# A change to a kernel

A Trainium2 kernel in raw Bass. Each change is traced through the code before it is run; then its result is given, and at the end why.

## The inputs

From the reference program:

~~~python
kernel_name = 'mk_xattn_ffn_d2_seqx_r8_d1ad93'
~~~

The reference program's inputs, by name, type and shape:

~~~text
x: float32 [4, 256, 256]
ctx_1024: float32 [4, 256, 128]
mask_BxS2_bf1: bool [4, 256]
L0_xattn_in_proj_w: float32 [256, 128]
L0_xattn_conv_w: float32 [256, 4]
L0_xattn_conv_b: float32 [256]
L0_xattn_x_proj_w: float32 [40, 256]
L0_xattn_dt_proj_w: float32 [256, 8]
L0_xattn_dt_proj_b: float32 [256]
L0_xattn_A_log: float32 [256, 16]
L0_xattn_D: float32 [256]
L0_ffn_gate_w: float32 [32, 256]
L0_ffn_w_gate_proj: float32 [32, 96, 256]
L0_ffn_w_up_proj: float32 [32, 96, 256]
L0_ffn_w_down_proj: float32 [32, 256, 96]
L1_xattn_Wq: float32 [256, 2048]
L1_xattn_Wk: float32 [128, 1024]
L1_xattn_Wv: float32 [128, 1024]
L1_xattn_Wo: float32 [2048, 256]
L1_ffn_centroids: float32 [16, 256]
L1_ffn_gate_bias: float32 [16]
L1_ffn_wg_s: float32 [256, 256]
L1_ffn_wu_s: float32 [256, 256]
L1_ffn_wd_s: float32 [256, 256]
L1_ffn_wg: float32 [16, 256, 128]
L1_ffn_wu: float32 [16, 256, 128]
L1_ffn_wd: float32 [16, 128, 256]
~~~

## The kernel

This version passes the check below. Parts that the changes do not touch are left out, as marked.

~~~python
from contextlib import ExitStack
import concourse.bass as bass
from concourse import mybir
F32 = mybir.dt.float32
F32R = mybir.dt.float32r
U8 = mybir.dt.uint8
ALU = mybir.AluOpType
ACT = mybir.ActivationFunctionType
AX_X = mybir.AxisListType.X
P = 128
BATCHES, SEQ, WIDTH = 4, 256, 256
TOKENS = BATCHES * SEQ
CHUNKS = TOKENS // P
HALVES = 2
HT = TOKENS // HALVES
HC = CHUNKS // HALVES
HB = BATCHES // HALVES
WH = WIDTH // P
CTX = 128
DI, DS, DC, DR = 256, 16, 4, 8
EH = DI // P
# ... lines 22 to 28 left out
HEADS, KV_HEADS, HD = 16, 8, 128
# ... lines 30 to 39 left out
SPLIT, MORE_SPLIT = 4, 2
# ... lines 41 to 43 left out
WHOLE, PLAIN = 4, 14
PAUSED = (8, 12)
EARLY_ROUTES = 2
LOG_CAP = 60.0
FOLD_RAW = 5
# ... lines 49 to 51 left out
PAIRS = (BLOCKS + 1) // 2
# ... lines 53 to 64 left out
        self.engine, self.sem, self.passed = engine, sem, {}
    def wait_ge(self, name, count):
        if count > self.passed.get(name, 0):
            self.engine.wait_ge(self.sem(name), count)
            self.passed[name] = count
class Chain:
    def __init__(self, waits, name):
        self.waits, self.name, self.count = waits, name, 0
    def step(self, instruction):
        self.count += 1
        instruction.then_inc(self.waits.sem(self.name), 1)
    def settle(self):
        self.waits.wait_ge(self.name, self.count)
# ... lines 78 to 81 left out
def build(nc, x, ctx_t, key_mask, in_proj_t, ssm_small, x_proj_t, dt_proj_t, gate_t, centroids_t, gate_bias,
          ffn0_w, attn_proj_w, attn_out_w, ffn1_w, out):
    stack = ExitStack()
    with stack:
        sem = Signals(nc, stack)
        top, region_of = [(nc.sbuf_base + 63) // 64 * 64], {}
        def place(name, shape, dtype=F32):
            size = 1
            for n in shape[1:]:
                size *= n
            size *= 1 if dtype == U8 else 4
            t = nc.alloc_sbuf_tensor_at(name, shape, dtype, offset=top[0])
            region_of[name] = top[0]
            top[0] += (size + 31) // 32 * 32
            return t
        def split_pair(name, shape):
            return (place(name + "_hi", shape, F32R), place(name + "_lo", shape, F32R))
        identity = place("identity", [P, P])
        x_tok = place("x_tok", [P, CHUNKS, WIDTH])
        ctx_sb = place("ctx_sb", [P, TOKENS])
        in_proj_sb = place("in_proj_sb", [P, DI])
        small_sb = place("small_sb", [P, EH, DC + 3 + DS])
        x_proj_sb = place("x_proj_sb", [P, EH, DR + 2 * DS])
        dt_proj_sb = place("dt_proj_sb", [DR, DI])
        decay = place("decay", [P, EH, DS])
# ... lines 107 to 122 left out
        xt_whole = place("xt_whole", [P, WH, HT])
        acc_sb = place("acc_sb", [P, WH, HT])
        logits = place("logits", [P, HC, E0])
# ... lines 126 to 136 left out
        top[0] = region_of["hidden0_hi"]
        fold_raw = [place(f"fold_raw{i}", [P, PIECE + WO_PIECE]) for i in range(2)]
        assert top[0] <= region_of["route_bc0"]
        top[0] = region_of["xt_hi0"]
        fold_raw += [place(f"fold_raw{i}", [P, PIECE + WO_PIECE]) for i in range(2, FOLD_RAW)]
        assert top[0] <= region_of["xt_whole"]
        top[0] = region_of["route_bc0"]
        fold_t = [place(f"fold_t{i}", [P, PIECE]) for i in range(2)]
        assert top[0] <= end
        top[0] = region_of["w2_hi"]
        fold_sb = [place(f"fold_sb{i}", [P, 2 * WO_PIECE]) for i in range(2)]
        assert top[0] <= region_of["gated0"]
        top[0] = region_of["gated0"]
        ones = place("ones", [P, P])
        dt_row = place("dt_row", [1, DI])
        assert top[0] <= region_of["hidden0_hi"]
# ... lines 153 to 158 stand in the diff
            w_whole.append(place(f"w_whole{i}", [P, PIECE]))
        hidden_whole = []
        for i in range(len(hidden_split)):
            top[0] = region_of[f"hidden{i}_hi"]
            hidden_whole.append(place(f"hidden_whole{i}", [P, HT]))
        top[0] = end
        shared_region = top[0]
        u_sb = place("u_sb", [P, HALVES, EH, HT])
        delta = place("delta", [P, HALVES, EH, HT])
        delta_u = place("delta_u", [P, HALVES, EH, HT])
        z_gate = place("z_gate", [P, CHUNKS, WIDTH])
        x_dbl = place("x_dbl", [DR + 2 * DS, TOKENS])
# ... lines 171 to 188 left out
        top[0] = shared_region
# ... lines 190 to 201 left out
        top[0] = region_of["gated0"]
        q_split = [split_pair(f"q_t{i}", [P, HT]) for i in range(4)]
        assert top[0] <= shared_region
        top[0] = (nc.sbuf_usable_end - 4 * E1 * PIECE) // 32 * 32
# ... lines 206 to 208 left out
        top[0] = region_of["experts"]
        experts_lo = place("experts_lo", [P, E1 * 3, WIDTH], F32R)
        top[0] = region_of["route_bc3"] + 4 * HT - 4 * E1 * 2 * WIDTH
# ... lines 212 to 214 left out
        top[0] = region_of["xt_whole"]
        nothing = place("nothing", [P, WIDTH])
        every = place("every", [P, P])
        earlier = place("earlier", [P, P])
# ... lines 219 to 231 left out
        top[0] = region_of["in_proj_sb"]
        sel_sums = place("sel_sums", [P, HC, E1])
        assert top[0] <= region_of["small_sb"]
        top[0] = attention_end
        slots_in = [place(f"slots_in{i}", [P, 2, WIDTH]) for i in range(3)]
        assert top[0] <= region_of["experts"]
        top[0] = region_of["ctx_hi"]
# ... lines 239 to 243 left out
        top[0] = region_of["mask_bias"]
# ... lines 245 to 247 left out
        top[0] = region_of["scores0"]
        slots_lo = [place(f"slots_lo{i}", [P, WH, 2 * P], F32R) for i in range(2)]
        back = [place(f"back{i}", [P, WIDTH]) for i in range(TOP1 * HC)]
# ... lines 251 to 253 left out
        top[0] = region_of["slots_out2"] + 4 * 2 * WIDTH
        shared_gated.append(place("shared_gated1", [P, HT]))
        assert top[0] <= region_of["scores0"]
        top[0] = region_of["w_raw0"]
# ... lines 258 to 260 left out
        top[0] = max(attention_end, experts_end)
        assert max(scan_end, top[0]) <= nc.sbuf_usable_end, (scan_end, top[0], nc.sbuf_usable_end)
        banks = stack.enter_context(nc.psum_tensor("bank", [P, 8, 512], F32))
        bank = [banks[:, i, :] for i in range(8)]
# ... lines 265 to 274 left out
        conv_w = [small_sb[:, :, j] for j in range(DC)]
        conv_b, skip_d, dt_bias = (small_sb[:, :, DC + j] for j in range(3))
# ... lines 277 to 404 left out
                return ((3, 3), (3, 3), (3, 7), (4, 5))[u - U0]
            return 4 + 2 * (u % 2), 5 + 2 * (u % 2)
        def router_of(k):
# ... lines 408 to 415 stand in the diff
            folded += len(folds_at[n])
        FOLDED = folded
        fold_step = {k: n for n, some in folds_at.items() for k in some}
# ... lines 419 to 425 stand in the diff
            at = Waits(e, sem)
            held, misc_taken = {}, [0]
            def take(b, freed):
                if b in held:
                    at.wait_ge(*held[b])
                held[b] = freed
                return bank[b]
            def misc(key, freed, ring=(0, 1)):
# ... lines 434 to 460 stand in the diff
                ps = take(dt_bank(h, c), ("delta", 2 * h + c + 1))
                e.matmul(ps[:, :], dt_row[0:1, c * P:(c + 1) * P],
                         ones[0:1, :].unsqueeze(1).broadcast_to([1, HC, P]), start=True, stop=False)
            def y_sum(h, n):
                tile = read_out[3 if n < 0 else n % 4]
                at.wait_ge(*(("skip", h + 1) if n < 0 else ("read", h * DS + n + 1)))
                for b in range(HB):
                    ps = take(b, ("y_added", 2 * h + b + 1)) if n < 0 else bank[b]
                    for l in range(SEQ // P):
                        for c in range(EH):
# ... lines 471 to 510 left out
            def route_logits_whole():
                at.wait_ge("xt_whole", WH)
# ... lines 513 to 516 left out
                last.then_inc(sem("logits"), 1)
# ... lines 518 to 526 left out
                last.then_inc(sem("logits"), 1)
# ... lines 528 to 605 left out
            def spread_route(u):
                at.wait_ge("route_rows", 1)
                at.wait_ge("consts", 7)
# ... lines 609 to 611 left out
            def count_earlier(k, ring=(0, 1)):
                r = router_of(k)
                at.wait_ge("sel_sums", r - 1)
                at.wait_ge("consts", 17)
# ... lines 616 to 636 left out
            def fold_turn(g):
                raw = fold_raw[g % FOLD_RAW]
                at.wait_ge("consts", 3)
                at.wait_ge(f"ld_fold{g % FOLD_RAW}", 32 * (g // FOLD_RAW + 1))
                for k, (b, n) in enumerate(zip(fold_banks(2 * g), (4, 2))):
                    ps = take(b, ("fold_t", 2 * g + k + 1))
                    for j in range(n):
                        cut = slice((4 * k + j) * P, (4 * k + j + 1) * P)
                        last = e.transpose(ps[:, j * P:(j + 1) * P], raw[:, cut], identity[:, :])
                    last.then_inc(sem("fold_turn"), 1)
            def fold_multiply(g):
                raw, turned = fold_raw[g % FOLD_RAW], fold_t[g % 2]
                at.wait_ge("fold_t", 2 * g + 2)
                b, other = fold_banks(2 * g + 1)
                ps = take(b, ("fold_sb", 2 * g + 1))
                for j in range(GROUP * WH):
                    last = e.matmul(ps[:, j * P:(j + 1) * P], turned[:, j * P:(j + 1) * P], turned[:, 4 * P:5 * P],
                                    start=True, stop=True)
# ... lines 655 to 678 stand in the diff
                    fold(k)
            for k in range(FOLDED, FOLD_STEPS):
                fold(k)
# ... lines 682 to 892 left out
            down(U0 + 3)
        @block.scalar
        def _(e):
# ... lines 896 to 909 stand in the diff
            def activate_delta(h):
                for c in range(EH):
                    at.wait_ge("dt", 2 * h + c + 1)
                    e.activation(delta[:, h, c, :], bank[dt_bank(h, c)][:, :], ACT.Exp).then_inc(sem("dt_exp"), 1)
                    at.wait_ge("dt_exp", 2 * h + c + 1)
                    e.activation(delta[:, h, c, :], delta[:, h, c, :], ACT.Ln, bias=1.0).then_inc(sem("dt_log"), 1)
            def scan_decay(h, n):
                i = h * DS + n
                at.wait_ge("decay_ready", 2)
                at.wait_ge("delta", 2 * h + 2)
# ... lines 920 to 922 left out
                else:
                    at.wait_ge("consts", 12)
# ... lines 925 to 930 left out
                last.then_inc(sem("decay"), 1)
            def normalise_z(h):
                at.wait_ge("shift", h + 1)
                at.wait_ge(f"ld_x{h}", 16)
                for t in range(h * HC, (h + 1) * HC):
                    last = e.activation(z_gate[:, t, :], x_tok[:, t, :], ACT.Identity, bias=z_shift[:, t:t + 1],
                                        scale=rstd[h][:, t - h * HC:t - h * HC + 1])
                last.then_inc(sem("z_norm"), 1)
            def activate_z():
                for b in range(BATCHES):
                    at.wait_ge("z_turn", b + 1)
# ... lines 942 to 948 stand in the diff
                    at.wait_ge("u", 2 * h + c + 1)
                    last = e.activation(read_out[3][:, c, :], u_sb[:, h, c, :], ACT.Copy, scale=skip_d[:, c:c + 1])
                last.then_inc(sem("skip"), 1)
            def round_weights(p):
                if p >= PIECES or p < WHOLE:
                    return
                n = pieces[p].shape[-1]
                r = (p - WHOLE) % RAW
                at.wait_ge(f"ld_raw{r}", 16 * ((p - WHOLE) // RAW + 1))
                if split_slot[p] >= SPLIT:
                    at.wait_ge("y_added", HB)
                elif split_before[p] is None and split_slot[p] < 2:
                    at.wait_ge("down", 2 * split_slot[p] + 2)
                elif split_before[p] is None:
                    for i in range(2):
                        at.wait_ge(f"fold_stored{i}", 16 * KV_HEADS // 2)
# ... lines 965 to 977 left out
            def move_logits(k):
                r = router_of(k)
                n = E0 if r < 2 else E1
                at.wait_ge("logits", r + 1)
# ... lines 982 to 1004 left out
            def normalise_x(k, chunks=range(HC)):
                h = half_of(k)
                at.wait_ge("shift", HALVES + SCALAR_NORMS.index(k) + 1)
                at.wait_ge("x_turn", 2 * (k - 2))
                for j in chunks:
                    last = e.activation(x_norm[:, j, :], x_tok[:, h * HC + j, :], ACT.Identity,
                                        bias=x_shift[:, j:j + 1], scale=rstd[h][:, j:j + 1])
# ... lines 1012 to 1027 left out
            def activate_gate(u):
# ... lines 1029 to 1032 left out
                e.activation(gated_of(u)[:, :], bank[gate_up_banks(u)[0]][:, :], ACT.Silu).then_inc(sem("silu"), 1)
# ... lines 1034 to 1043 left out
                    copy(fold_t[g % 2][:, first:end], bank[b][:, 0:end - first], "fold_t")
            def fold_copy(g):
                at.wait_ge(f"fold_stored{g % 2}", 16 * (g // 2))
# ... lines 1047 to 1080 stand in the diff
                    copy_fold(k)
                if n >= DS - 2:
                    for k in range(2):
# ... lines 1084 to 1087 left out
            for k in range(FOLDED, FOLD_STEPS):
# ... lines 1089 to 1098 left out
            def keep_route(u):
                at.wait_ge("spread", u + 1)
                at.wait_ge("fold", 2 * KV_HEADS)
# ... lines 1102 to 1132 left out
            def round_projected(g, q):
                if g < GROUPS:
                    j = GROUP * g + q
                    at.wait_ge("q", j + 1)
                    at.wait_ge("scores", HB * (j - 3))
# ... lines 1138 to 1148 left out
            def soften(i):
                at.wait_ge("masked", 2 * i + 2)
                at.wait_ge("probs_turn", i - 2)
                for r in range(2):
                    last = e.activation(probs[i % 3][:, r, :], scores_sb[i % 2][:, r, :], ACT.Exp, scale=-1.0,
                                        bias=row_min[i % 2][:, r:r + 1], accum_out=row_sum[i % 3][:, r:r + 1])
# ... lines 1155 to 1254 left out
        def _(e):
            at = Waits(e, sem)
            own = Chain(at, "vector_chain")
            def flat2(t):
# ... lines 1259 to 1278 stand in the diff
                own.settle()
                for j in range(HC):
                    own.step(e.bn_aggr(mean_var[h][:, j, :], stats[h][:, j, :]))
                own.settle()
                e.tensor_scalar(rstd[h][:, :], mean_var[h][:, :, 1], LN_EPS, None, ALU.add).then_inc(sem("var"), 1)
            def normalise_x(k):
# ... lines 1285 to 1290 left out
                for j in range(HC):
                    last = e.tensor_scalar(x_norm[:, j, :], x_tok[:, h * HC + j, :], mean_var[h][:, j, 0:1],
                                           rstd[h][:, j:j + 1], ALU.subtract, ALU.mult)
                last.then_inc(sem("x_norm"), 1)
            def find_x_shift(k):
# ... lines 1296 to 1298 left out
                e.scalar_tensor_tensor(out=x_shift[:, :], in0=mean_var[h][:, :, 0], scalar=-1.0, in1=rstd[h][:, :],
                                       op0=ALU.mult, op1=ALU.mult).then_inc(sem("shift"), 1)
            def find_z_shift(h):
# ... lines 1302 to 1323 stand in the diff
                e.tensor_tensor(drive[i % 2][:, :, :], delta_u[:, h, :, :],
                                b_rows[i % 3][:, :].unsqueeze(1).broadcast_to([P, EH, HT]),
                                ALU.mult).then_inc(sem("drive"), 1)
            def scan_state(h, n):
                i = h * DS + n
                at.wait_ge("decay", i + 1)
# ... lines 1330 to 1332 left out
                e.tensor_tensor_scan(flat2(state[i % 2][:, :, :]), flat2(factor[:, :, :]),
                                     flat2(drive[i % 2][:, :, :]), 0.0, ALU.mult, ALU.add).then_inc(sem("state"), 1)
            def scan_read(h, n):
# ... lines 1336 to 1341 left out
                e.tensor_tensor(read_out[n % 4][:, :, :], state[i % 2][:, :, :],
                                c_rows[i % 3][:, :].unsqueeze(1).broadcast_to([P, EH, HT]),
                                ALU.mult).then_inc(sem("read"), 1)
            def gate_y(h):
                at.wait_ge("y_sum", (h + 1) * (DS + 1))
                for b in range(HB):
                    at.wait_ge("z_gate", h * HB + b + 1)
                    t = h * HC + 2 * b
                    e.tensor_tensor(bank[b][:, :], bank[b][:, :], z_gate[:, t:t + 2, :].rearrange("p t w -> p (t w)"),
                                    ALU.mult).then_inc(sem("y_gated"), 1)
            def add_to_x(t, b, name, count):
                two = x_tok[:, t:t + 2, :].rearrange("p t w -> p (t w)")
                e.tensor_tensor(two, two, bank[b][:, :], ALU.add).then_inc(sem(name), 1)
                at.wait_ge(name, count)
# ... lines 1356 to 1478 left out
                                       op0=ALU.mult, op1=ALU.add).then_inc(sem("base"), 1)
# ... lines 1480 to 1492 left out
            def find_expert_of(k, parts=range(0, BLOCKS, 8)):
# ... lines 1494 to 1507 left out
                late = compared[:, 0:2, :].rearrange("p a n -> p (a n)")[:, 0:2 * PAIRS]
# ... lines 1509 to 1538 left out
            def copy_acc(k):
                at.wait_ge(*finished(k))
                e.tensor_copy(acc_sb[:, 1, :], bank[acc_banks(k)[1]][:, :]).then_inc(sem("acc_copy"), 1)
# ... lines 1542 to 1580 left out
            def multiply_hidden(u):
# ... lines 1582 to 1584 left out
                if plain(u):
                    e.tensor_tensor(h, g, h, ALU.mult).then_inc(sem("mul"), 1)
# ... lines 1587 to 1592 left out
                    e.tensor_tensor(hidden_whole[u % 3][:, :], h, route_bc[route_slot[u]][:, :],
                                    ALU.mult).then_inc(sem("hid"), 1)
                elif routed[u]:
                    e.tensor_tensor(h, g, h, ALU.mult).then_inc(sem("mul"), 1)
                    at.wait_ge("mul", muls[u])
                    at.wait_ge(f"ld_route{route_slot[u]}", route_landed[u])
                    e.tensor_tensor(h, h, route_bc[route_slot[u]][:, :], ALU.mult).then_inc(sem("hid"), 1)
                else:
                    e.scalar_tensor_tensor(out=h, in0=g, scalar=SHARED_RATIO, in1=h, op0=ALU.mult,
                                           op1=ALU.mult).then_inc(sem("hid"), 1)
            def rest_hidden(u):
                if plain(u):
                    return
# ... lines 1606 to 1637 stand in the diff
            add_y(0)
            scan_state(1, 0)
            normalise_x(2)
            scan_read(1, 0)
            scan_state(1, 1)
            scan_drive(1, 2)
# ... lines 1644 to 1655 left out
            for u in range(U0):
# ... lines 1657 to 1663 left out
                if u == U0 - 8:
                    at.wait_ge("ld_late", 64)
                    e.tensor_scalar(mask_bias[:, :, :], mask_u8[:, :, :], 1.0, -MASKED, ALU.subtract,
                                    ALU.mult).then_inc(sem("mask_bias"), 1)
# ... lines 1668 to 1862 left out
        def _(e):
            at = Waits(e, sem)
            own = Chain(at, "gpsimd_chain")
            def scale_norm(h, count):
                at.wait_ge("consts", 3)
                at.wait_ge("var", count)
                e.tensor_tensor(rstd[h][:, :], rstd[h][:, :], half_power[:, :], ALU.pow).then_inc(sem("rstd"), 1)
            def rest_weights(p):
# ... lines 1871 to 1875 left out
                e.tensor_tensor(lo[:, 0:n], w_raw[(p - WHOLE) % RAW][:, 0:n], hi[:, 0:n].bitcast(F32),
                                ALU.subtract).then_inc(sem("w_lo"), 1)
            e.memset(identity[:, :], 0.0).then_inc(sem("consts"), 1)
            at.wait_ge("consts", 1)
            e.affine_select(out=identity[:, :], in_=identity[:, :], compare_op=ALU.not_equal, fill=1.0, base=0,
# ... lines 1881 to 1886 stand in the diff
                            pattern=[[1, EARLY_ROUTES * P]], channel_multiplier=-I0).then_inc(sem("consts"), 1)
            at.wait_ge("consts", 6)
            e.affine_select(out=route_pick[:, :], in_=route_pick[:, :], compare_op=ALU.is_ge, fill=0.0, base=I0 - 1,
                            pattern=[[-1, EARLY_ROUTES * P]], channel_multiplier=I0).then_inc(sem("consts"), 1)
# ... lines 1891 to 1898 left out
            def scan_drive(h, n):
                i = h * DS + n
                at.wait_ge("delta_u", EH * (h + 1))
                at.wait_ge("drive", i)
                at.wait_ge(f"ld_b{i % 3}", 16 * (i // 3 + 1))
                at.wait_ge("state", i - 1)
                at.wait_ge("read", i - 1)
                e.tensor_tensor(drive[i % 2][:, :, :], delta_u[:, h, :, :],
                                b_rows[i % 3][:, :].unsqueeze(1).broadcast_to([P, EH, HT]),
                                ALU.mult).then_inc(sem("drive"), 1)
            for i in range(5):
                e.memset(decay_t[i][:, :, :].rearrange("p c (b s) -> p (c b) s", b=HB)[:, :, 0:1],
# ... lines 1911 to 1918 stand in the diff
            def make_sort_consts():
                at.wait_ge("up", WHOLE)
                e.memset(nothing[:, :], 0.0).then_inc(sem("consts"), 1)
                e.memset(every[:, :], 1.0).then_inc(sem("consts"), 1)
                e.memset(earlier[:, :], 1.0).then_inc(sem("consts"), 1)
                at.wait_ge("consts", 15)
                e.affine_select(out=earlier[:, :], in_=earlier[:, :], compare_op=ALU.is_ge, fill=0.0, base=-1,
                                pattern=[[1, P]], channel_multiplier=-1).then_inc(sem("consts"), 1)
                e.iota(numbers[:, :], pattern=[[1, BLOCKS]], base=1, channel_multiplier=0,
                       allow_small_or_imprecise_dtypes=True).then_inc(sem("consts"), 1)
            def scatter_x(h, i):
# ... lines 1930 to 1932 left out
                at.wait_ge("cleared", 16 * HALVES)
                e.indirect_dma_start(slots_dram[h], bass.IndirectOffsetOnAxis(slot_of_token[h][:, m, j:j + 1], 0),
                                     x_norm[:, j, :], None).then_inc(sem(f"scattered{h}"), 16)
            def gather_outs(h):
                at.wait_ge("routed", h * HC * TOP1)
                for m in (1, 0):
                    for i in range(OUTS):
                        at.wait_ge(f"outs_stored{i}", 16 * (((h + 1) * PAIRS - m - i + OUTS - 1) // OUTS))
                    for j in range(HC):
# ... lines 1942 to 1946 left out
                        ).then_inc(sem(f"back{m}"), 16)
# ... lines 1948 to 1963 left out
            def normalise(i):
# ... lines 1965 to 1971 left out
                e.tensor_tensor(probs[i % 3][:, :, :], probs[i % 3][:, :, :],
                                row_scale[i % 3][:, :].unsqueeze(2).broadcast_to([P, 2, SEQ]),
                                ALU.mult).then_inc(sem("normed"), 1)
# ... lines 1975 to 2001 left out
        def _(e):
            at = Waits(e, sem)
            def load(dst, src, name):
                e.dma_start(dst, src).then_inc(sem(name), 16)
            def fetch(p):
                if p >= PIECES:
                    return
                if p < WHOLE:
                    load(w_whole[p][:, :], pieces[p], f"ld_whole{p}")
                    return
                at.wait_ge("w_lo", nth_split(p) - RAW)
                if U0 <= p < FFN1_PIECES:
                    for i in range(2):
                        at.wait_ge(f"fold_stored{i}", 16 * KV_HEADS // 2)
                r = (p - WHOLE) % RAW
                load(w_raw[r][:, 0:pieces[p].shape[-1]], pieces[p], f"ld_raw{r}")
            def store_bc(h):
                tok = slice(h * HT, (h + 1) * HT)
                at.wait_ge("x_dbl_sb", h + 1)
                e.dma_start(bc_dram[:, tok], x_dbl[DR:, tok]).then_inc(sem("bc_stored"), 16)
# ... lines 2022 to 2037 left out
            def load_fold(g):
                at.wait_ge("fold", 2 * (g - FOLD_RAW + 1))
                load(fold_raw[g % FOLD_RAW][:, 0:PIECE], attn_proj_w[g], f"ld_fold{g % FOLD_RAW}")
                load(fold_raw[g % FOLD_RAW][:, PIECE:], attn_out_w[g], f"ld_fold{g % FOLD_RAW}")
# ... lines 2042 to 2045 left out
            def load_routes(upto, stored):
                while loaded[0] < len(routed_units) and routed_units[loaded[0]] < upto:
# ... lines 2048 to 2057 left out
                    for expert, first, n in route_parts(u):
                        load(route_bc[route_slot[u]][first:first + n, :],
                             rows(route_dram[half][expert:expert + 1, :], n), f"ld_route{route_slot[u]}")
                    loaded[0] += 1
            def store_out(k, pair):
                t = half_of(k) * HC + 2 * pair
                at.wait_ge("added", 2 * (k - 4) + pair + 1)
# ... lines 2065 to 2100 stand in the diff
                    if fold_step.get(2 * g + 1, DS) + 2 == n:
                        store_fold(g)
# ... lines 2103 to 2108 stand in the diff
            store_fold(KV_HEADS - 1)
            load_b(1, 6)
            store_route(2)
# ... lines 2112 to 2114 left out
            fetch(4)
            fetch(5)
# ... lines 2117 to 2128 left out
            def clear_slots(h):
                at.wait_ge("consts", 13)
                e.dma_start(slots_dram[h].rearrange("(b p) w -> p b w", p=P),
                            nothing[:, :].unsqueeze(1).broadcast_to([P, BLOCKS, WIDTH])).then_inc(sem("cleared"), 16)
            def load_expert(x):
                at.wait_ge("y_added", 2 * HALVES)
# ... lines 2135 to 2166 left out
            at.wait_ge("bc_stored", 16 * HALVES)
            for i in range(2):
                at.wait_ge(f"fold_stored{i}", 16 * KV_HEADS // 2)
            at.wait_ge("route_stored", 16 * HALVES)
# ... lines 2171 to 2220 left out
~~~

## The check

Each version is built for the chip and then run in the instruction-level simulator with its race detector on. The run must end, and the outputs must be finite and agree with the reference within bounds. A version can fail by a data race, a semaphore race, a deadlock, NaN or inf, wrong values, a read of memory that it has not written, or a refusal by the build. The simulator fills memory that was never written with NaN and refuses most reads of bytes that still belong to an earlier tile.

## Change 1, to the kernel above

~~~diff
--- before.py
+++ after.py
@@ -153,6 +153,12 @@
         top[0] = region_of["hidden2_lo"]
         route_pick = place("route_pick", [E0, EARLY_ROUTES * P])
         assert max(region_of["fold_raw0"], region_of["fold_raw1"]) + 4 * (PIECE + WO_PIECE) <= region_of["hidden2_lo"]
+        top[0] = region_of["xt_whole"]
+        conv_in = place("conv_in", [P, DC, DI])
+        assert top[0] <= region_of["acc_sb"]
+        conv_rows = place("conv_rows", [DC, DI])
+        conv_pick = place("conv_pick", [DC, DC * P])
+        assert top[0] <= region_of["logits"]
         w_whole = []
         for i in range(WHOLE):
             top[0] = region_of[f"w{i // 2}_{('hi', 'lo')[i % 2]}"]
@@ -408,8 +414,10 @@
             return {2: 0, 3: 1, 6: 2, 7: 3}[k]
         SCALAR_NORMS = (3, 4, 5, 6)
         bank_of = {}
-        FOLD_FROM, FOLD_STEPS = 4, 2 * KV_HEADS
-        FOLD_TWICE = (7, 10, 13)
+        FOLD_FROM, FOLD_STEPS = 5, 2 * KV_HEADS
+        FOLD_TWICE = (7, 9, 11, 13)
+        LATE_U, LATE_DELTA, Z_AT = 0, 3, 5
+        CONV_TURNED, CONV_ROWS, CONV_SPREAD, CONV_SCALED = 1, 2, 2 + DC, 3 + DC
         folds_at, folded = {}, 0
         for n in range(FOLD_FROM, DS):
             folds_at[n] = list(range(folded, folded + (2 if n in FOLD_TWICE else 1)))
@@ -419,7 +427,7 @@
         def fold_banks(k):
             return (6, 7) if k < FOLDED else (2, 3)
         def dt_bank(h, c):
-            return ((7, 0), (6, 1))[h][c]
+            return ((7, 0), (7, 6))[h][c]
         block = stack.enter_context(nc.Block())
         @block.tensor
         def _(e):
@@ -434,27 +442,47 @@
                 b = bank_of[key] = ring[misc_taken[0] % 2]
                 misc_taken[0] += 1
                 return take(b, freed)
-            def project_in(h, c):
+            def project_in(c, tokens):
                 at.wait_ge("ld_in_proj", 16)
-                at.wait_ge(f"ld_ctx{h}", 16)
-                ps = take(2 + 2 * h + c, ("conv", 2 * h + c + 1))
-                e.matmul(ps[:, :], in_proj_sb[:, c * P:(c + 1) * P], ctx_sb[:, h * HT:(h + 1) * HT],
+                at.wait_ge("ld_ctx0", 16)
+                e.matmul(bank[2 + c][:, tokens], in_proj_sb[:, c * P:(c + 1) * P], ctx_sb[:, tokens],
                          start=True, stop=True).then_inc(sem("proj_in"), 1)
-            def project_x_dbl(h):
+            def turn_conv():
+                at.wait_ge("consts", 3)
+                at.wait_ge("ld_small", 16)
+                for c in range(EH):
+                    last = e.transpose(bank[4][0:DC, c * P:(c + 1) * P], small_sb[:, c, 0:DC], identity[:, :])
+                last.then_inc(sem("conv_in"), CONV_TURNED)
+            def spread_conv(taps):
+                at.wait_ge("conv_in", CONV_ROWS)
+                at.wait_ge("gpsimd_chain", 3)
+                for j in taps:
+                    e.matmul(bank[4 + j // 2][:, j % 2 * DI:(j % 2 + 1) * DI], conv_pick[:, j * P:(j + 1) * P],
+                             conv_rows[:, :], start=True, stop=True).then_inc(sem("conv_in"), 1)
+            def convolve(c):
+                at.wait_ge("conv_in", CONV_SCALED)
+                at.wait_ge("ld_ctx1", 16)
+                ps = take(6 + c, ("u", EH + c + 1))
+                out_of = ps.rearrange("p (b s) -> p b s", b=HB)
+                ctx_of = ctx_sb[:, HT:].rearrange("p (b s) -> p b s", b=HB)
+                for back in range(DC):
+                    last = e.matmul(out_of[:, :, back:], conv_in[:, DC - 1 - back, c * P:(c + 1) * P],
+                                    ctx_of[:, :, :SEQ - back], start=back == 0, stop=back == DC - 1)
+                last.then_inc(sem("conv_in"), 1)
+            def project_x_dbl(h, c):
                 at.wait_ge("ld_proj", 64)
-                ps = take(6, ("x_dbl_sb", h + 1))
-                for c in range(EH):
-                    at.wait_ge("u", 2 * h + c + 1)
-                    last = e.matmul(ps[0:DR + 2 * DS, :], x_proj_sb[:, c, :], u_sb[:, h, c, :],
-                                    start=c == 0, stop=c == EH - 1)
-                last.then_inc(sem("x_dbl"), 1)
-            def project_dt(h):
+                ps = take(6, ("x_dbl_sb", h + 1)) if c == 0 else bank[6]
+                at.wait_ge("u", 2 * h + c + 1)
+                last = e.matmul(ps[0:DR + 2 * DS, :], x_proj_sb[:, c, :], u_sb[:, h, c, :],
+                                start=c == 0, stop=c == EH - 1)
+                if c == EH - 1:
+                    last.then_inc(sem("x_dbl"), 1)
+            def project_dt(h, c):
                 at.wait_ge("ld_proj", 64)
                 at.wait_ge("x_dbl_sb", h + 1)
-                for c in range(EH):
-                    ps = bank[dt_bank(h, c)]
-                    e.matmul(ps[:, :], dt_proj_sb[:, c * P:(c + 1) * P], x_dbl[0:DR, h * HT:(h + 1) * HT],
-                             start=False, stop=True).then_inc(sem("dt"), 1)
+                ps = bank[dt_bank(h, c)]
+                e.matmul(ps[:, :], dt_proj_sb[:, c * P:(c + 1) * P], x_dbl[0:DR, h * HT:(h + 1) * HT],
+                         start=False, stop=True).then_inc(sem("dt"), 1)
             def bias_dt(h, c):
                 at.wait_ge("ld_proj", 64)
                 at.wait_ge("consts", 4)
@@ -655,24 +683,32 @@
                 last.then_inc(sem("fold"), 1)
                 ps = take(other, ("fold_sb", 2 * g + 2))
                 e.matmul(ps[:, :], turned[:, 5 * P:6 * P], raw[:, PIECE:], start=True, stop=True).then_inc(sem("fold"), 1)
-            for c in range(EH):
-                project_in(0, c)
-            for c in range(EH):
-                project_in(1, c)
             def fold(k):
                 (fold_multiply if k % 2 else fold_turn)(k // 2)
-            at.wait_ge("consts", 3)
+            turn_conv()
+            for b in range(HB):
+                project_in(0, slice(b * SEQ, (b + 1) * SEQ))
+            project_in(1, slice(0, HT))
+            spread_conv(range(2))
+            project_x_dbl(0, 0)
+            spread_conv(range(2, DC))
+            bias_dt(0, 0)
+            project_x_dbl(0, 1)
+            bias_dt(0, 1)
             for c in range(EH):
-                bias_dt(0, c)
-            project_x_dbl(0)
-            project_dt(0)
-            project_x_dbl(1)
+                project_dt(0, c)
             for c in range(EH):
-                bias_dt(1, c)
-            project_dt(1)
+                convolve(c)
             for n in range(-1, DS):
                 y_sum(0, n)
-                if n == 1:
+                if n == LATE_U:
+                    for c in range(EH):
+                        project_x_dbl(1, c)
+                if n == LATE_DELTA - 1:
+                    for c in range(EH):
+                        bias_dt(1, c)
+                        project_dt(1, c)
+                if n == Z_AT - 1:
                     turn_z(0)
                     turn_z(1)
                 for k in folds_at.get(n, ()):
@@ -896,14 +932,18 @@
             at = Waits(e, sem)
             def copy(out, source, name):
                 e.activation(out, source, ACT.Copy).then_inc(sem(name), 1)
-            def first_tap(h, c):
-                at.wait_ge("proj_in", 2 * h + c + 1)
-                e.activation(u_sb[:, h, c, :], bank[2 + 2 * h + c][:, :], ACT.Copy,
+            def first_tap(c, tokens, nth):
+                at.wait_ge("proj_in", nth)
+                e.activation(u_sb[:, 0, c, tokens], bank[2 + c][:, tokens], ACT.Copy,
                              scale=conv_w[DC - 1][:, c:c + 1]).then_inc(sem("first_tap"), 1)
             def activate_u(h, c):
-                at.wait_ge("conv", 2 * h + c + 1)
-                e.activation(u_sb[:, h, c, :], u_sb[:, h, c, :], ACT.Silu,
-                             bias=conv_b[:, c:c + 1]).then_inc(sem("u"), 1)
+                if h == 0:
+                    at.wait_ge("conv", HB + c)
+                    source = u_sb[:, 0, c, :]
+                else:
+                    at.wait_ge("conv_in", CONV_SCALED + c + 1)
+                    source = bank[6 + c][:, :]
+                e.activation(u_sb[:, h, c, :], source, ACT.Silu, bias=conv_b[:, c:c + 1]).then_inc(sem("u"), 1)
             def move_x_dbl(h):
                 at.wait_ge("x_dbl", h + 1)
                 copy(x_dbl[:, h * HT:(h + 1) * HT], bank[6][0:DR + 2 * DS, :], "x_dbl_sb")
@@ -942,7 +982,6 @@
                     e.activation(z_gate[:, b * EH:(b + 1) * EH, :].rearrange("p c s -> p (c s)"), bank[6 + b % 2][:, :],
                                  ACT.Silu).then_inc(sem("z_gate"), 1)
             def make_skip(h):
-                at.wait_ge("conv", 2 * HALVES)
                 if h > 0:
                     at.wait_ge("y_sum", DS + 1)
                 for c in range(EH):
@@ -1047,34 +1086,39 @@
                 for k in range(2):
                     at.wait_ge("fold", 2 * g + k + 1)
                     copy(fold_sb[g % 2][:, k * WO_PIECE:(k + 1) * WO_PIECE], bank[fold_banks(2 * g + 1)[k]][:, :], "fold_sb")
+            e.dma_start(ctx_sb[:, 0:HT], ctx_t[:, 0:HT]).then_inc(sem("ld_ctx0"), 16)
             e.preload_act_table_set("silu_and_others")
             at.wait_ge("ld_small", 16)
             def copy_fold(k):
                 (fold_copy if k % 2 else fold_copy_turned)(k // 2)
-            first_tap(0, 0)
-            first_tap(0, 1)
-            first_tap(1, 0)
+            for b in range(HB):
+                first_tap(0, slice(b * SEQ, (b + 1) * SEQ), b + 1)
+            first_tap(1, slice(0, HT), HB + 1)
             activate_u(0, 0)
-            first_tap(1, 1)
             activate_u(0, 1)
-            move_x_dbl(0)
-            activate_u(1, 0)
-            activate_u(1, 1)
             e.preload_act_table_set("natural_log_exp_and_others")
             e.activation(decay[:, :, :], a_log, ACT.Exp).then_inc(sem("a_exp"), 1)
             activate_delta(0)
-            move_x_dbl(1)
             for n in range(2):
                 scan_decay(0, n)
-            activate_delta(1)
             make_skip(0)
-            normalise_z(0)
             for n in range(DS):
                 if n + 2 < DS:
                     scan_decay(0, n + 2)
-                if n == 0:
+                if n == LATE_U:
+                    e.preload_act_table_set("silu_and_others")
+                    activate_u(1, 0)
+                    activate_u(1, 1)
+                    e.preload_act_table_set("natural_log_exp_and_others")
+                if n == LATE_U + 1:
+                    normalise_z(0)
+                    move_x_dbl(1)
+                if n == LATE_U + 2:
                     normalise_z(1)
-                if n == 2:
+                if n == LATE_DELTA:
+                    activate_delta(1)
+                if n == Z_AT:
+                    e.preload_act_table_set("silu_and_others")
                     activate_z()
                     e.preload_act_table_set("exp_and_others")
                 for k in folds_at.get(n - 1, ()):
@@ -1259,20 +1303,36 @@
                 return t.rearrange("p a b -> p (a b)")
             def split_rest(out_lo, source, out_hi, name):
                 e.tensor_tensor(out_lo, source, out_hi.bitcast(F32), ALU.subtract).then_inc(sem(name), 1)
-            def convolve(h, c):
-                out = u_sb[:, h, c, :].rearrange("p (b s) -> p b s", b=HB)
-                x_in = bank[2 + 2 * h + c][:, :].rearrange("p (b s) -> p b s", b=HB)
-                at.wait_ge("ld_small", 16)
-                at.wait_ge("first_tap", 2 * h + c + 1)
+            def convolve(c, back, batches):
+                late = u_sb[:, 0, c, :].rearrange("p (b s) -> p b s", b=HB)[:, batches, back:]
+                x_in = bank[2 + c][:, :].rearrange("p (b s) -> p b s", b=HB)[:, batches, :SEQ - back]
+                return e.scalar_tensor_tensor(out=late, in0=x_in, scalar=conv_w[DC - 1 - back][:, c:c + 1], in1=late,
+                                              op0=ALU.mult, op1=ALU.add)
+            def convolve_by_batch():
                 for back in range(1, DC):
-                    late = out[:, :, back:]
-                    last = e.scalar_tensor_tensor(out=late, in0=x_in[:, :, :SEQ - back],
-                                                  scalar=conv_w[DC - 1 - back][:, c:c + 1], in1=late,
-                                                  op0=ALU.mult, op1=ALU.add)
+                    for b in range(HB):
+                        at.wait_ge("first_tap", b + 1)
+                        if back > 1:
+                            at.wait_ge("vector_chain", own.count - (HB - 1 if back < DC - 1 else HB - 1 - b))
+                        last = convolve(0, back, slice(b, b + 1))
+                        if back < DC - 1:
+                            own.step(last)
+                        else:
+                            last.then_inc(sem("conv"), 1)
+            def convolve_whole():
+                at.wait_ge("first_tap", HB + 1)
+                for back in range(1, DC):
+                    own.settle()
+                    last = convolve(1, back, slice(0, HB))
                     if back < DC - 1:
                         own.step(last)
-                        own.settle()
                 last.then_inc(sem("conv"), 1)
+            def scale_in_proj():
+                at.wait_ge("conv_in", CONV_SPREAD)
+                at.wait_ge("ld_in_proj", 16)
+                e.tensor_tensor(conv_in[:, :, :], banks[:, 4:6, :].rearrange("p k (j d) -> p (k j) d", j=2),
+                                in_proj_sb[:, :].unsqueeze(1).broadcast_to([P, DC, DI]),
+                                ALU.mult).then_inc(sem("conv_in"), 1)
             def chunk_stats(h, j):
                 own.step(e.bn_stats(stats[h][:, j, :], x_tok[:, h * HC + j, :]))
             def find_variance(h):
@@ -1302,22 +1362,20 @@
                 at.wait_ge("rstd", h + 1)
                 e.scalar_tensor_tensor(out=z_shift[:, h * HC:(h + 1) * HC], in0=mean_var[h][:, :, 0], scalar=-1.0,
                                        in1=rstd[h][:, :], op0=ALU.mult, op1=ALU.mult).then_inc(sem("shift"), 1)
-            def make_delta_u(h):
-                for c in range(EH):
-                    at.wait_ge("dt_log", 2 * h + c + 1)
-                    e.scalar_tensor_tensor(out=delta[:, h, c, :], in0=delta[:, h, c, :], scalar=LOG_CAP,
-                                           in1=bank[dt_bank(h, c)][:, :], op0=ALU.min,
-                                           op1=ALU.max).then_inc(sem("delta"), 1)
-                for c in range(EH):
-                    at.wait_ge("delta", 2 * h + c + 1)
-                    at.wait_ge("u", 2 * h + c + 1)
-                    e.tensor_tensor(delta_u[:, h, c, :], delta[:, h, c, :], u_sb[:, h, c, :],
-                                    ALU.mult).then_inc(sem("delta_u"), 1)
+            def make_delta(h, c):
+                at.wait_ge("dt_log", 2 * h + c + 1)
+                e.scalar_tensor_tensor(out=delta[:, h, c, :], in0=delta[:, h, c, :], scalar=LOG_CAP,
+                                       in1=bank[dt_bank(h, c)][:, :], op0=ALU.min,
+                                       op1=ALU.max).then_inc(sem("delta"), 1)
+            def make_delta_u(h, c):
+                at.wait_ge("delta", 2 * h + c + 1)
+                at.wait_ge("u", 2 * h + c + 1)
+                e.tensor_tensor(delta_u[:, h, c, :], delta[:, h, c, :], u_sb[:, h, c, :],
+                                ALU.mult).then_inc(sem("delta_u"), 1)
             def scan_drive(h, n):
                 if n >= DS:
                     return
                 i = h * DS + n
-                at.wait_ge("conv", 2 * HALVES)
                 at.wait_ge("delta_u", EH * (h + 1))
                 at.wait_ge(f"ld_b{i % 3}", 16 * (i // 3 + 1))
                 at.wait_ge("state", i - 1)
@@ -1606,32 +1664,44 @@
                 hi, lo = hidden_of(u)
                 at.wait_ge("hid_hi", nth_pair(u))
                 split_rest(lo[:, :], bank[gate_up_banks(u)[1]][:, :], hi[:, :], "hid_lo")
-            for c in range(EH):
-                convolve(0, c)
-            for c in range(EH):
-                convolve(1, c)
+            at.wait_ge("conv_in", CONV_TURNED)
+            e.tensor_copy(conv_rows[:, :], bank[4][0:DC, 0:DI]).then_inc(sem("conv_in"), 1)
+            at.wait_ge("ld_small", 16)
+            convolve_by_batch()
+            convolve_whole()
             at.wait_ge("ld_x0", 16)
             for j in range(HC):
                 chunk_stats(0, j)
             find_variance(0)
-            at.wait_ge("conv", 2 * HALVES)
+            at.wait_ge("x_dbl", 1)
+            e.tensor_copy(x_dbl[:, 0:HT], bank[6][0:DR + 2 * DS, :]).then_inc(sem("x_dbl_sb"), 1)
+            scale_in_proj()
+            at.wait_ge("a_exp", 1)
+            e.tensor_scalar(decay[:, :, :], decay[:, :, :], -1.0, None, ALU.mult).then_inc(sem("decay_ready"), 1)
+            at.wait_ge("conv", HB + 1)
+            at.wait_ge("conv_in", CONV_SCALED)
             e.memset(banks[:, 2:6, :].rearrange("p k (b s) -> p (k b) s", b=HB)[:, :, 0:1],
                      0.0).then_inc(sem("decay_ready"), 1)
             at.wait_ge("ld_x1", 16)
-            for j in range(HC):
+            for j in range(2):
                 chunk_stats(1, j)
-            find_variance(1)
-            at.wait_ge("a_exp", 1)
-            e.tensor_scalar(decay[:, :, :], decay[:, :, :], -1.0, None, ALU.mult).then_inc(sem("decay_ready"), 1)
-            find_z_shift(0)
-            make_delta_u(0)
+            make_delta(0, 0)
+            chunk_stats(1, 2)
+            make_delta(0, 1)
+            make_delta_u(0, 1)
             scan_drive(0, 0)
-            find_z_shift(1)
+            chunk_stats(1, 3)
             for n in range(DS):
                 scan_state(0, n)
+                if n == 0:
+                    find_variance(1)
+                    find_z_shift(0)
+                if n in (LATE_DELTA + 1, LATE_DELTA + 2):
+                    make_delta(1, n - LATE_DELTA - 1)
+                    make_delta_u(1, n - LATE_DELTA - 1)
                 scan_read(0, n)
                 if n == 0:
-                    make_delta_u(1)
+                    find_z_shift(1)
             at.wait_ge("drive", DS + 1)
             scan_drive(1, 1)
             gate_y(0)
@@ -1881,6 +1951,13 @@
                             pattern=[[-1, P]], channel_multiplier=1).then_inc(sem("consts"), 1)
             e.memset(half_power[:, :], -0.5).then_inc(sem("consts"), 1)
             e.memset(ones[:, :], 1.0).then_inc(sem("consts"), 1)
+            own.step(e.memset(conv_pick[:, :], 1.0))
+            own.settle()
+            own.step(e.affine_select(out=conv_pick[:, :], in_=conv_pick[:, :], compare_op=ALU.is_ge, fill=0.0, base=0,
+                                     pattern=[[1, DC * P]], channel_multiplier=-P))
+            own.settle()
+            own.step(e.affine_select(out=conv_pick[:, :], in_=conv_pick[:, :], compare_op=ALU.is_ge, fill=0.0, base=P - 1,
+                                     pattern=[[-1, DC * P]], channel_multiplier=P))
             e.memset(route_pick[:, :], 1.0).then_inc(sem("consts"), 1)
             at.wait_ge("consts", 5)
             e.affine_select(out=route_pick[:, :], in_=route_pick[:, :], compare_op=ALU.is_ge, fill=0.0, base=0,
@@ -1911,8 +1988,13 @@
                          0.0).then_inc(sem("consts"), 1)
             split_gates()
             scale_norm(0, 1)
+            at.wait_ge("delta", 1)
+            at.wait_ge("u", 1)
+            e.tensor_tensor(delta_u[:, 0, 0, :], delta[:, 0, 0, :], u_sb[:, 0, 0, :],
+                            ALU.mult).then_inc(sem("delta_u"), 1)
+            scan_drive(0, 1)
             scale_norm(1, 2)
-            for n in range(1, DS):
+            for n in range(2, DS):
                 scan_drive(0, n)
             scan_drive(1, 0)
             scale_norm(0, 3)
@@ -2065,36 +2147,37 @@
                 at.wait_ge("routed", (k - 8) * TOP1 * HC + HC + 2 * pair + 2)
                 e.dma_start(out_dram[:, t:t + 2, :], x_tok[:, t:t + 2, :]).then_inc(sem("out_stored"), 16)
             load(in_proj_sb[:, :], in_proj_t, "ld_in_proj")
-            for h in range(HALVES):
-                load(ctx_sb[:, h * HT:(h + 1) * HT], ctx_t[:, h * HT:(h + 1) * HT], f"ld_ctx{h}")
             load(small_sb[:, :, :], ssm_small, "ld_small")
+            load(x_proj_sb[:, :, :], x_proj_t, "ld_proj")
+            load(dt_proj_sb[:, :], dt_proj_t, "ld_proj")
             for c in range(EH):
                 e.dma_start(dt_row[0:1, c * P:(c + 1) * P], ssm_small[:, c, DC + 2:DC + 3].rearrange("p a -> a p"),
                             allow_slow_non_contiguous=True).then_inc(sem("ld_proj"), 16)
             for h in range(HALVES):
                 load(x_tok[:, h * HC:(h + 1) * HC, :], x_dram[:, h * HC:(h + 1) * HC, :], f"ld_x{h}")
-            load(x_proj_sb[:, :, :], x_proj_t, "ld_proj")
-            load(dt_proj_sb[:, :], dt_proj_t, "ld_proj")
+                if h == 0:
+                    load(ctx_sb[:, HT:], ctx_t[:, HT:], "ld_ctx1")
             load(gate_raw[:, :, :], gate_t, "ld_late")
             load(cent_raw[:, :, :], centroids_t, "ld_late")
             load(bias_bc[:, :], rows(gate_bias, P), "ld_late")
             load(mask_u8[:, :, :].rearrange("p b s -> p (b s)"), rows(key_mask, P), "ld_late")
-            for g in range(2):
-                load_fold(g)
             store_bc(0)
             for n in range(3):
                 load_b(0, n)
                 load_c(0, n)
+                if n < 2:
+                    load_fold(n)
             load_b(0, 3)
-            store_bc(1)
             for n in range(DS):
                 if n > 0:
                     load_b(*divmod(n + 3, DS))
                 load_c(*divmod(n + 3, DS))
-                if n < SPLIT:
-                    fetch(n)
+                if n == LATE_U + 2:
+                    store_bc(1)
                 if n + 2 < FOLD_RAW:
                     load_fold(n + 2)
+                if 0 <= n - FOLD_RAW + 1 < 2:
+                    fetch(n - FOLD_RAW + 1)
                 for g in range(KV_HEADS):
                     if g >= FOLD_RAW and fold_step[2 * (g - FOLD_RAW) + 1] + 1 == n:
                         load_fold(g)
@@ -2103,6 +2186,8 @@
             load_b(1, 3)
             load_b(1, 4)
             load_c(1, 3)
+            for p in range(2, WHOLE):
+                fetch(p)
             store_fold(KV_HEADS - 2)
             load_b(1, 5)
             load_c(1, 4)
~~~

### Trace

1. Hunks in order.
- Placement: `conv_in` over `xt_whole`; `conv_rows` and `conv_pick` over `acc_sb`.
- Constants: `FOLD_FROM` 5, new `FOLD_TWICE`, LATE_* and CONV_* counts, and `dt_bank(1, c)` becomes 7, 6.
- PE: half 0 of the projection goes to banks 2 and 3, with bank 2 in two batches. Tap rows go through banks 4 and 5, and half 1 is convolved by matmul into banks 6 and 7. The x_dbl, dt and z work moves.
- Scalar: `first_tap` by token slice, `activate_u(1, c)` from PSUM, `move_x_dbl(0)` gone, one ctx load added.
- Vector: `convolve_by_batch`, `convolve_whole`, `scale_in_proj`, a copy of x_dbl, split delta work.
- GpSimd: `conv_pick` and `delta_u[:, 0, 0]`.
- Sync: loads reordered.

2. Space. `conv_in` takes 4 * 256 * 4 = 4096 bytes, exactly `xt_whole` (2 * 512 * 4). `conv_rows` 1024 plus `conv_pick` 2048 is 3072, within the 4096 of `acc_sb`. `fold_raw2..4` end by `region_of["xt_whole"]`. `nothing`, `every` and `earlier` share these bytes, but `make_sort_consts` waits for `("up", WHOLE)`, and PE issues its up matmuls after `convolve`. Both asserts hold.

3. Pick matrix. The first select keeps i - 128p >= 0, the second 127 - i + 128p >= 0, so row p is one on [128p, 128p + 127]. With K = 4, tap j spreads row j of `conv_rows` to 128 partitions. Each GpSimd step settles before the next, and PE waits for `gpsimd_chain` 3. Earlier steps on that chain would stand in unprinted lines; none is printed.

4. `conv_in` counts. The transposes give 1; vector waits 1 and its copy gives 2. PE waits 2 and four spreads give 3..6 = `CONV_SPREAD`. Vector waits 6 and gives 7 = `CONV_SCALED`. PE waits 7, then 8 and 9, which scalar awaits as `CONV_SCALED + c + 1`. Every increment follows the previous phase, so no wait is met by the wrong one. Bank 4 is overwritten only after the copy behind count 2.

5. Algebra. Tap j lies at bank 4 + j//2, column (j%2)*256, matching the `(k j) d` view. `conv_in[:, j, d]` is tap times projection. The first matmul (back 0, start=True) covers all 512 columns; back 1, 2, 3 add to columns `back:` of each batch from ctx shifted by back. That is the causal convolution. `scale_in_proj` has one PSUM input, which VectorE may take.

6. Vector chain. Back 1 gives counts 1, 2. Back 2, b = 0 waits 2 - 1 = 1 and gives 3; b = 1 waits 2 and gives 4. Back 3, b = 0 waits 4 - 1 = 3; b = 1 waits 4. Each batch waits for its own previous tap. `convolve_whole` settles each time. `conv` reaches 3, and `activate_u(0, c)` waits 2 + c. The same-engine reads are fenced.

7. Bank 2 with three engines. PE issues `project_in(0, slice(0, 256))`, then `project_in(0, slice(256, 512))`, both on `bank[2]`. Each increments `proj_in`. Scalar `first_tap(0, slice(0, 256), 1)` waits only `at.wait_ge("proj_in", nth)` with nth = 1. Does anything keep the second matmul off the bank while scalar reads it? The second `project_in` waits on `ld_in_proj` and `ld_ctx0`, both already passed, and has no `take`. So PE writes columns 256..511 of bank 2 while scalar may read columns 0..255 on all four quadrants. The bytes are disjoint, but the Trainium skill's PSUM page states that two engines on one bank and quadrant at once collide even at disjoint columns, and that the guard must be by bank.

8. The same bank again. Vector's `convolve(0, 1, slice(0, 1))` waits `first_tap` 1 and reads columns 0..254. Scalar's second `first_tap` reads columns 256..511 after `proj_in` 2. Nothing orders these two either; the skill counts read against read. The old code waited for the whole-bank matmul and then the whole-bank `first_tap`. Bank 3 keeps that form through `HB + 1`.

9. Other banks. `convolve(0)` takes 6 behind `("x_dbl_sb", 1)` and `convolve(1)` takes 7 behind `("delta", 1)`. `project_x_dbl(1, 0)` takes 6 behind `("u", 3)`. `bias_dt(1, 0)` takes 7 behind `("u", 4)` and `bias_dt(1, 1)` takes 6 behind `("x_dbl_sb", 2)`. Bank 0 passes to `y_sum` behind `("delta", 2)`. The memset of banks 2..5 waits `conv` 3 and `conv_in` 7. These are guarded by whole bank.

10. Liveness. Scalar n = 0 needs `convolve`, which needs `delta` 1 from vector before its loop. PE after `y_sum(0, 2)` needs `x_dbl_sb` 2, from scalar n = 1. Scalar n = 3 needs `dt` 3 and 4, issued by PE at n = 2. Vector n = 4 and 5 make `delta` 3 and 4; if `turn_z` at PE n = 4 takes bank 6 it waits for `delta` 4, and scalar has already issued decay through n = 3, so vector n = 5 can run. `var` 2 comes after `scan_state(0, 0)`, and GpSimd has issued drive 1 before it waits. No cycle appears.

11. Two engines increment `delta_u`: GpSimd for (0, 0), vector for (0, 1). A wait of 2 needs both, since h = 1 increments come only after vector has itself passed 2. `drive` 1 comes from vector before GpSimd waits for it.

12. Folds. Steps 5..15 hold 11 + 4 = 15 folds, the old 12 + 3. `fold_step` of 13 is 14, so `store_fold(6)` falls after the loop as written; groups 0..5 store at n = 8, 9, 11, 12, 13, 15. `load_fold` 5, 6, 7 fall at n = 7, 8, 10. `fetch` covers 0 and 1 at n = 4 and 5, then 2 and 3. `ld_proj` still totals 64.

13. Removed `conv` waits. In `make_skip` and vector `scan_drive` they came after the same engine had already waited for `conv` 4. Whether `read_out` or `drive` shares bytes with `ctx_sb` is in unprinted lines, so nothing rests on it.

14. Weighing. Arithmetic, counts and liveness close. The one open place is bank 2, where PE's second batch matmul and scalar's first read are unordered, followed by scalar against vector. It lies at the start of the kernel and would be met first. A detector that compares bytes only would let it through; one that guards banks should report it. The forecast is a PSUM bank conflict, with real doubt about the detector's granularity.

Verdict before the run: it fails with a data race (chance of passing: 46 in 100).

### Result

The version failed with a data race.

~~~text
PsumBankConflict: PSUM bank conflict (core 0): Activation READ(bank) and the earlier PE WRITE(bank) both use PSUM bank 2, partitions 0-31, and nothing orders them: the earlier instruction is PE instruction #4 and engine Activation is only synchronized with PE instructions through #3.
Prior Instruction I-267 :  PE Matmult out=[dt.float32@bank_set+1280:[[4096, 128], [1, 256]]] in=[dt.float32@ctx_sb_51_set+256:[[1024, 128], [1, 256]], dt.float32@in_proj_sb_52_set:[[256, 128], [1, 128]]] start_tensor_calc=True stop_tensor_calc=True tile_size=(128, 128) tile_position=(0, 0)  update:S[proj_in]++1
Current Instruction I-6488 : ACT Activation wait:S[proj_in]>=1 out=[dt.float32@u_sb_133_set:[[2048, 128], [1, 256]]] in=[dt.float32@bank_set+1024:[[4096, 128], [1, 256]], 0, dt.float32@small_sb_53_set+3:[[46, 128], [23, 1]], 0] func=ActivationFunctionType.Copy  update:S[first_tap]++1
~~~

## Trying a fix

Step 7 found it: PE instruction #4 is the second `project_in` of chunk 0, writing 1280 = 1024 + 256 in bank 2, while `first_tap` reads from 1024 behind `proj_in` 1. Step 8's scalar and vector reads need the same cure, so batch 1 moves to bank 1, idle until `y_sum(0, -1)`.

~~~diff
--- before.py
+++ after.py
@@ -429,4 +429,6 @@
         def dt_bank(h, c):
             return ((7, 0), (7, 6))[h][c]
+        def in_bank(c, start):
+            return bank[1 if start else 2 + c]
         block = stack.enter_context(nc.Block())
         @block.tensor
@@ -446,5 +448,5 @@
                 at.wait_ge("ld_in_proj", 16)
                 at.wait_ge("ld_ctx0", 16)
-                e.matmul(bank[2 + c][:, tokens], in_proj_sb[:, c * P:(c + 1) * P], ctx_sb[:, tokens],
+                e.matmul(in_bank(c, tokens.start)[:, tokens], in_proj_sb[:, c * P:(c + 1) * P], ctx_sb[:, tokens],
                          start=True, stop=True).then_inc(sem("proj_in"), 1)
             def turn_conv():
@@ -935,5 +937,5 @@
             def first_tap(c, tokens, nth):
                 at.wait_ge("proj_in", nth)
-                e.activation(u_sb[:, 0, c, tokens], bank[2 + c][:, tokens], ACT.Copy,
+                e.activation(u_sb[:, 0, c, tokens], in_bank(c, tokens.start)[:, tokens], ACT.Copy,
                              scale=conv_w[DC - 1][:, c:c + 1]).then_inc(sem("first_tap"), 1)
             def activate_u(h, c):
@@ -1306,5 +1308,5 @@
             def convolve(c, back, batches):
                 late = u_sb[:, 0, c, :].rearrange("p (b s) -> p b s", b=HB)[:, batches, back:]
-                x_in = bank[2 + c][:, :].rearrange("p (b s) -> p b s", b=HB)[:, batches, :SEQ - back]
+                x_in = in_bank(c, batches.start)[:, :].rearrange("p (b s) -> p b s", b=HB)[:, batches, :SEQ - back]
                 return e.scalar_tensor_tensor(out=late, in0=x_in, scalar=conv_w[DC - 1 - back][:, c:c + 1], in1=late,
                                               op0=ALU.mult, op1=ALU.add)
~~~

Each batch of chunk 0 now has its own bank, and the existing counts of `proj_in` and `first_tap` order PE, scalar and vector on each. Bank 1 has no `take` before `y_sum(0, -1)`, whose wait for `skip` 1 follows `activate_u(0, 0)` and so `conv` 2, the end of both batches. No count or space total moves. The remaining risk is a hidden fault, chiefly the removed `conv` waits, whose overlap with the later `ctx_sb` reads rests on lines left out. Chance of passing: 79 in 100.

The patched version passed the check.

The pass confirms that nothing else stopped this version in the check; it was not run on a chip. The patch cures the fault by separation: writes, first taps and convolution of the second batch all use bank 1, so no wait is added and the overlap by batch stays. It gives up only an idle bank. A wait for `proj_in` 2 alone would have left step 8's pair unordered. That bank 1 is idle until `y_sum(0, -1)` rests on the printed order of PE's calls.

## Why change 1 failed

The deciding rule is in the Trainium skill's PSUM page: two engines must not be in one bank and quadrant at once, even at disjoint columns, and reads against reads count. Before the change, one matmul filled each bank, `first_tap` waited for it, and `convolve` waited for that `first_tap`. The page reports `PSUM_COLLISION`, with wrong data for colliding readers, so the results on a chip can be wrong when the accesses overlap. This kernel on a chip: not run.

The trace in hindsight. The forecast was right, and step 7 decided it. Step 8 named a second conflict: vector's `convolve(0, 1, slice(0, 1))` against scalar's second `first_tap` on bank 2. It is not in the message. In the patched version the first reads bank 2 and the second bank 1, so it is gone. Step 14's doubt about a detector that "compares bytes only" is settled: it reports banks. Step 3 was wrong to leave room for earlier chain steps in unprinted GpSimd lines: the only lines left out ahead of the three printed steps are inside `rest_weights`, which is defined there and not called before them. Step 13 leaves sharing with `ctx_sb` open because the placements are not printed; the patched version passed with those `conv` waits still removed.

To carry over. When a change splits one PSUM bank's matmul into column pieces so that readers can start early, check that each read and each PE write on the same bank and quadrant are ordered, whichever comes first, and that scalar and vector are not in that bank and quadrant at once, not just that the columns are disjoint.
